# Two-layer graph convolution with batch norm and capacity-limited mixture-of-experts feed-forward

A Trainium2 kernel in raw Bass, and a series of changes to it. Each change is traced through the code, then its result is given.

VectorE normalises the node rows in seven groups, TensorE and ScalarE push them through a two-matrix layer, and SP stores the result as a message table in HBM. Pool gathers messages by source node, TensorE multiplies each chunk by a weighted selection matrix, and VectorE adds the windows into `agg_h`; batch-norm coefficients follow, and all of this but the row normalisation runs twice. A residual, a second row normalisation and a gate assign each node to an expert slot, rows are scattered to `slot_in`, the experts run from two alternating weight buffers, and Pool gathers each node's row back, which `combine` weights and adds to `x_rows`. Every engine has its own instruction stream, and all order between them, as well as reuse of a buffer on one engine, is made by counting semaphores.

## The inputs

The reference program's inputs, by name, type and shape:

~~~text
x: float32 [3125, 256]
src: int32 [53125]
dst: int32 [53125]
edge_weight: float32 [53125]
L0_gnn_c1_w1: float32 [256, 256]
L0_gnn_c1_b1: float32 [256]
L0_gnn_c1_w2: float32 [256, 256]
L0_gnn_c1_b2: float32 [256]
L0_gnn_c1_g: float32 [256]
L0_gnn_c1_b: float32 [256]
L0_gnn_bn1_g: float32 [256]
L0_gnn_bn1_b: float32 [256]
L0_gnn_c2_w1: float32 [256, 256]
L0_gnn_c2_b1: float32 [256]
L0_gnn_c2_w2: float32 [256, 256]
L0_gnn_c2_b2: float32 [256]
L0_gnn_c2_g: float32 [256]
L0_gnn_c2_b: float32 [256]
L0_gnn_bn2_g: float32 [256]
L0_gnn_bn2_b: float32 [256]
L0_ffn_gate_w: float32 [256, 8]
L0_ffn_gate_b: float32 [8]
L0_ffn_w1: float32 [8, 256, 1024]
L0_ffn_b1: float32 [8, 1024]
L0_ffn_w2: float32 [8, 1024, 256]
L0_ffn_b2: float32 [8, 256]
~~~

## The kernel

This version passes the check below. Parts that the changes do not touch are left out, as marked.

~~~python
from contextlib import ExitStack
import concourse.bass as bass
from concourse import mybir
P = 128
ALU = mybir.AluOpType
ACT = mybir.ActivationFunctionType
F32 = mybir.dt.float32
I32 = mybir.dt.int32
U32 = mybir.dt.uint32
AX_X = mybir.AxisListType.X
AX_XY = mybir.AxisListType.XY
RMAX = bass.bass_isa.ReduceOp.max
EPS = 1e-5
FLT_MAX = 3.4028234663852886e38
CAPACITY_FACTOR = 1.25
VECTORS = ["c1_b1", "c1_b2", "c1_g", "c1_b", "bn1_g", "bn1_b", "c2_b1", "c2_b2", "c2_g", "c2_b", "bn2_g", "bn2_b"]
def gnn_moe_kernel(nc, x, src, dst, edge_weight, vectors, c1_w1, c1_w2, c2_w1, c2_w2,
                   gate_w, gate_b, ffn_w1, ffn_b1, ffn_w2, ffn_b2, out):
    N, C = x.shape
    E = src.shape[0]
    NE = gate_w.shape[1]
    FF = ffn_w1.shape[2]
    H = C // P
    KF = FF // P
    NT = -(-N // P)
    TAIL = N - (NT - 1) * P
    GT = 4
    GN = GT * P
    NG = (NT - 1) // GT
    LAST = NG
    CAP = -(-int(CAPACITY_FACTOR * N * 4) // (4 * NE))
    SLOTS = -(-CAP // P) * P
    ST = SLOTS // P
    NC_ = -(-E // P)
    ROWB = 4
    ROWQ = NC_ // ROWB
    U = 16
    ROUNDS = NC_ // U
    LOOK = 4
    SR = 8
    WR = 8
    NWIN = NT
    NA = N - 1 + P
    TW = NC_ + U
    assert H == 2 and NT == NG * GT + 1 and NC_ == ROWB * ROWQ and ROUNDS * U == NC_ and ROWQ <= P
    assert CAP == 489 and NWIN * P <= NA and (E - (NC_ - 1) * P) > 0 and NG == 6
    EDGE_TAIL = E - (NC_ - 1) * P
    def tiles_of(g):
        return 1 if isinstance(g, int) and g == LAST else GT
    def rows_of(g):
        return TAIL if isinstance(g, int) and g == LAST else P
    def cols_of(g):
        return TAIL if isinstance(g, int) and g == LAST else GN
    with ExitStack() as ctx:
        def sb(name, shape, dt=F32):
            return ctx.enter_context(nc.sbuf_tensor(name, shape, dt))
        def sem(name):
            return ctx.enter_context(nc.semaphore(name))
        table = nc.dram_tensor("msg_table", (N, C), F32, kind="Internal").ap()
        slot_in = nc.dram_tensor("slot_in", (NE * SLOTS, C), F32, kind="Internal").ap()
        slot_out = nc.dram_tensor("slot_out", (NE * SLOTS, C), F32, kind="Internal").ap()
# ... lines 62 to 115 left out
        wide_f = wring[:, 1, 0:NWIN * P]
        hmid = [t[:, 0:KF * CAP].rearrange("p (f n) -> p f n", f=KF) for t in (agg, xT)]
        w1e = [wring[:, q, 0:H * FF].rearrange("p (h f) -> p h f", h=H) for q in range(2)]
        w2e = [wring[:, q, H * FF:H * FF + KF * C].rearrange("p (k c) -> p k c", k=KF) for q in range(2)]
        b2b = stage[:, :, :, :].rearrange("p a b c -> p (a b) c")
        zero_rows = xlT[:, :, :].rearrange("p h n -> p (h n)").rearrange("p (s c) -> p s c", c=C)
        flat = msgs[:, :, :].rearrange("p u c -> p (u c)")
        xe = [msgs[:, ST * q:ST * q + ST, :] for q in range(2)]
        y_sb = [msgs[:, ST * (2 + q):ST * (3 + q), :] for q in range(2)]
        xeT = sel[:, :, :].rearrange("p (h s) c -> p h (s c)", h=H)
        er = [flat[0:ROWQ, 512 * i:512 * i + 512].rearrange("q (b p) -> q b p", b=ROWB) for i in range(7)]
        esrc_i, edst_i = er[0].bitcast(I32), er[1].bitcast(I32)
        esrc_f, edst_f, erel_f, ew_f = er[2], er[3], er[4], er[5]
        bank = [ctx.enter_context(nc.psum_tensor(f"bank{i}", [P, 512], F32)) for i in range(8)]
        consts_made = sem("consts_made")
        rank_made = sem("rank_made")
        edge_pad = sem("edge_pad")
        edges_loaded = sem("edges_loaded")
        params_loaded = sem("params_loaded")
        edge_step = sem("edge_step")
        viol_all = sem("viol_all")
        edge_turned = sem("edge_turned")
        tables_made = sem("tables_made")
        params_turned = sem("params_turned")
        params_made = sem("params_made")
        pool_passed = sem("pool_passed")
        pe_passed = sem("pe_passed")
        dve_passed = sem("dve_passed")
        x_loaded = [sem(f"x_loaded{i}") for i in range(2)]
        ln_step = sem("ln_step")
        var_ready = sem("var_ready")
        sd_ready = sem("sd_ready")
        ln_ready = sem("ln_ready")
        xt_turned = sem("xt_turned")
        in_ready = sem("in_ready")
        h_summed = sem("h_summed")
        h_ready = sem("h_ready")
        g_summed = sem("g_summed")
        g_ready = sem("g_ready")
        g_stored = [sem(f"g_stored{i}") for i in range(2)]
# ... lines 156 to 165 left out
        gen_win_added = sem("gen_win_added")
        agg_done = sem("agg_done")
        bn_step = sem("bn_step")
        bn_var = sem("bn_var")
# ... lines 170 to 205 left out
        def group_rows(ap, g):
            if isinstance(g, int) and g == LAST:
                return ap[LAST * GN:N, :].rearrange("(t p) c -> p t c", t=1)
            return ap[bass.ds(g * GN, GN), :].rearrange("(t p) c -> p t c", p=P)
        def groups(eng, body, start=0):
            pairs = (NG - start) // 2
            with eng.Fori(0, pairs) as i:
                for q in range(2):
                    body(i * 2 + (start + q), (start + q) % 2)
            for g in range(start + 2 * pairs, NG + 1):
                body(g, g % 2)
        @block.sync
        def _(sp):
            full = (ROWB - 1) * ROWQ * P
            for ap, to in ((src, esrc_i), (dst, edst_i), (edge_weight, ew_f)):
                if to is ew_f:
                    sp.wait_ge(edge_pad, 1)
                sp.dma_start(to[:, 0:ROWB - 1, :], ap[0:full].rearrange("(b q p) -> q b p", p=P, q=ROWQ)
                             ).then_inc(edges_loaded, 16)
                sp.dma_start(to[0:ROWQ - 1, ROWB - 1, :], ap[full:(NC_ - 1) * P].rearrange("(q p) -> q p", p=P)
                             ).then_inc(edges_loaded, 16)
                if to is ew_f:
                    sp.dma_start(to[ROWQ - 1:ROWQ, ROWB - 1, P - EDGE_TAIL:P],
                                 ap[(NC_ - 1) * P:E].rearrange("(q p) -> q p", q=1)).then_inc(edges_loaded, 16)
                else:
                    sp.dma_start(to[ROWQ - 1:ROWQ, ROWB - 1, :], ap[E - P:E].rearrange("(q p) -> q p", q=1)
                                 ).then_inc(edges_loaded, 16)
            def load_x(g, q):
                if not isinstance(g, int) or g >= 2:
                    sp.wait_ge(x_loaded[q], (g // 2) * 16 if isinstance(g, int) else (g - q) * 8)
                n, r = tiles_of(g), rows_of(g)
                sp.dma_start(x_rows[0:r, bass.ds(g * GT, n), :], group_rows(x, g)).then_inc(x_loaded[q], 16)
            for g in range(NG + 1):
                load_x(g, g % 2)
            def store_rows(layer):
                def body(g, q):
                    sp.wait_ge(g_ready, g + (layer * (NG + 1) + 1))
                    n, r = tiles_of(g), rows_of(g)
                    sp.dma_start(group_rows(table, g), stage[0:r, q, 0:n, :]).then_inc(g_stored[q], 16)
                return body
            groups(sp, store_rows(0))
            def load_expert(e, q):
                sp.dma_start(w1e[q], ffn_w1[bass.ds(e, 1), :, :].rearrange("e (h p) f -> p (e h) f", p=P)
                             ).then_inc(w_loaded[q], 16)
                sp.dma_start(w2e[q], ffn_w2[bass.ds(e, 1), :, :].rearrange("e (k p) c -> p (e k) c", p=P)
                             ).then_inc(w_loaded[q], 16)
            load_expert(0, 0)
            sp.wait_ge(zeros_made, 1)
            for e in range(NE):
                sp.dma_start(slot_in[e * SLOTS:(e + 1) * SLOTS, :].rearrange("(t p) c -> p t c", p=P), zero_rows
                             ).then_inc(slots_zeroed, 16)
            for e in range(0, NE, ST):
                sp.dma_start(slot_out.rearrange("(e s) c -> s e c", e=NE)[CAP:SLOTS, e:e + ST, :],
                             zero_rows[0:SLOTS - CAP, :, :]).then_inc(slots_zeroed, 16)
            groups(sp, store_rows(1))
            sp.wait_ge(agg_done, 2)
            load_expert(1, 1)
            for q in range(2):
                sp.wait_ge(g_stored[q], 16 * (NG + 2 if q == 0 else NG))
            sp.dma_start(b2b, ffn_b2.rearrange("(o e) c -> o e c", o=1).broadcast_to([P, NE, C])).then_inc(b2_loaded, 16)
            for k in range(GT):
                sp.wait_ge(dispatched[k], 16 * (NG + (1 if k == 0 else 0)))
            def load_slots(e, q):
                sp.dma_start(xe[q], slot_in[bass.ds(e * SLOTS, SLOTS), :].rearrange("(t p) c -> p t c", p=P)
                             ).then_inc(xe_loaded[q], 16)
            def store_slots(e, q):
                sp.wait_ge(y_ready, e + 1)
                sp.dma_start(slot_out[bass.ds(e * SLOTS, (ST - 1) * P), :].rearrange("(t p) c -> p t c", p=P),
                             y_sb[q][:, 0:ST - 1, :]).then_inc(y_stored[q], 16)
                sp.dma_start(slot_out[bass.ds(e * SLOTS + (ST - 1) * P, CAP - (ST - 1) * P), :],
                             y_sb[q][0:CAP - (ST - 1) * P, ST - 1, :]).then_inc(y_stored[q], 16)
            load_slots(0, 0)
            load_slots(1, 1)
            with sp.Fori(0, NE // 2 - 1) as i:
                for q in range(2):
                    e = i * 2 + q
# ... lines 282 to 286 left out
            def store_out(t, k, r):
                sp.wait_ge(out_ready, t + 1)
                sp.dma_start(out[bass.ds(t * P, r), :], x_rows[0:r, t, :] if isinstance(t, int)
                             else x_rows[0:r, bass.ds(t, 1), :].rearrange("p o c -> p (o c)")).then_inc(out_stored[k], 16)
            with sp.Fori(0, NG) as i:
                for k in range(GT):
                    store_out(i * GT + k, k, P)
            store_out(NT - 1, 0, TAIL)
            for k in range(GT):
                sp.wait_ge(out_stored[k], 16 * (NG + (1 if k == 0 else 0)))
            for q in range(2):
                sp.wait_ge(g_stored[q], 16 * (NG + 2 if q == 0 else NG))
                sp.wait_ge(y_stored[q], 32 * (NE // 2))
            sp.wait_ge(slots_zeroed, 16 * (NE + NE // ST))
        @block.gpsimd
        def _(pool):
            pool.memset(ew_f, 0.0).then_inc(edge_pad, 1)
            pool.iota(iota_w[:, :], pattern=[[1, P]], base=0, channel_multiplier=0,
                      allow_small_or_imprecise_dtypes=True).then_inc(consts_made, 1)
            pool.memset(ident[:, :], 0.0).then_inc(consts_made, 1)
            pool.memset(tri[:, :], 1.0).then_inc(consts_made, 1)
            pool.memset(ones[:, :], 1.0).then_inc(consts_made, 1)
            pool.wait_ge(consts_made, 4)
# ... lines 310 to 319 left out
            pool.wait_ge(edge_step, 7)
            pool.partition_all_reduce(viol[0:ROWQ, 3:4], viol[0:ROWQ, 2:3], ROWQ, RMAX).then_inc(viol_all, 1)
            for layer in range(2):
                if layer:
# ... lines 324 to 330 left out
                                       ).then_inc(agg_init, 1)
                pool.wait_ge(g_stored[0], 16 * (NG // 2 + 1) * (layer + 1))
                pool.wait_ge(g_stored[1], 16 * (NG // 2) * (layer + 1))
                def round_(i, first):
                    for k in range(U):
                        if k % (U // 2) == 0:
                            pool.wait_ge(idx_ready, i * 2 + (2 * ROUNDS * layer + k // (U // 2) + 1))
                        if not first:
                            pool.wait_ge(msg_used, i * U + (layer * NC_ + k + 1 - U))
                        pool.sem_inc(pool_passed, 1)
                        pool.indirect_dma_start(msgs[:, k, :], None, table,
                                                bass.IndirectOffsetOnAxis(ap=idx_slots[:, k:k + 1], axis=0)
                                                ).then_inc(gathered[k], 16)
                round_(0, layer == 0)
                with pool.Fori(1, ROUNDS) as i:
                    round_(i, False)
            pool.wait_ge(slots_ready, 1)
            pool.wait_ge(slots_zeroed, 16 * (NE + NE // ST))
            for t in range(NT):
                k, r = t % GT, P if t < NT - 1 else TAIL
                if t >= GT:
                    pool.wait_ge(dispatched[k], 16 * (t // GT))
                pool.indirect_dma_start(slot_in, bass.IndirectOffsetOnAxis(ap=slot_s[0:r, t:t + 1], axis=0),
                                        rows2_t[0:r, t, :], None, bounds_check=NE * SLOTS - 1, oob_is_err=False
                                        ).then_inc(dispatched[k], 16)
            for q in range(2):
                pool.wait_ge(y_stored[q], 32 * (NE // 2))
            for t in range(NT):
                k, r = t % GT, P if t < NT - 1 else TAIL
                if t >= GT:
                    pool.wait_ge(out_ready, t - GT + 1)
                pool.indirect_dma_start(rows2_t[0:r, k, :], None, slot_out,
                                        bass.IndirectOffsetOnAxis(ap=slot_g[0:r, t:t + 1], axis=0)
                                        ).then_inc(back[k], 16)
        @block.scalar
        def _(act):
# ... lines 367 to 378 left out
            def root(g, base):
                n, r = tiles_of(g), rows_of(g)
                act.wait_ge(var_ready, g + (base + 1))
                act.activation(sd[0:r, 0:n], veps[0:r, 0:n], ACT.Sqrt).then_inc(sd_ready, 1)
            def table_group(layer, pre):
                def body(g, q):
                    c = cols_of(g)
                    seen = layer * (NG + 1)
                    if layer == 0:
                        pre(g)
                        act.wait_ge(xt_turned, g + 1)
                        for h in range(H):
                            last = act.copy(xT_h[:, h, bass.ds(g * GN, c)], bank[h][:, 0:c])
                        last.then_inc(in_ready, 1)
                    else:
                        for h in range(H):
                            last = act.activation(x2T[:, h, bass.ds(g * GN, c)], agg_h[:, h, bass.ds(g * GN, c)],
                                                  ACT.Relu, bias=coefB[:, 1, h:h + 1], scale=coefA[:, 1, h:h + 1])
                        last.then_inc(in_ready, 1)
                    act.wait_ge(h_summed, g + (seen + 1))
                    for h in range(H):
                        col = (6 * layer) * H + h
                        last = act.activation(hT[:, h, 0:c], bank[2 + h][:, 0:c], ACT.Relu, bias=pcol[:, col:col + 1])
                    last.then_inc(h_ready, 1)
                return body
            act.wait_ge(params_made, 2)
            root(0, 0)
            def pre(g):
                if isinstance(g, int):
                    if g < LAST:
                        root(g + 1, 0)
                else:
                    root(g + 1, 0)
            body0 = table_group(0, pre)
            with act.Fori(0, NG // 2 - 1) as i:
                for q in range(2):
                    body0(i * 2 + q, q)
            for g in range(NG - 2, NG + 1):
                body0(g, g % 2)
            for layer in range(2):
                def round_(i, first):
                    for half in range(2):
                        if not first:
                            act.wait_ge(msg_used, i * U + (layer * NC_ + (half + 1) * (U // 2) - U))
                        act.copy(idx_slots[:, half * (U // 2):(half + 1) * (U // 2)],
                                 src_t[:, bass.ds(i * U + half * (U // 2), U // 2)]).then_inc(idx_ready, 1)
                if layer == 0:
                    act.wait_ge(tables_made, 3)
                round_(0, layer == 0)
                with act.Fori(1, ROUNDS) as i:
                    round_(i, False)
                def bn_root(n):
                    act.wait_ge(bn_var, n + 1)
                    act.activation(bsd[:, :], bve[:, :], ACT.Sqrt).then_inc(bn_sd, 1)
                bn_root(2 * layer)
                act.wait_ge(bn_coef, 2 * layer + 1)
                def apply(g, q):
                    c = cols_of(g)
                    for h in range(H):
                        last = act.activation(agg_h[:, h, bass.ds(g * GN, c)], agg_h[:, h, bass.ds(g * GN, c)], ACT.Relu,
                                              bias=coefB[:, 2 * layer, h:h + 1], scale=coefA[:, 2 * layer, h:h + 1])
                    last.then_inc(bn_applied, 1)
# ... lines 441 to 446 left out
            def relu_o(g, q):
                c = cols_of(g)
                act.wait_ge(z_ready, g + 1)
                for h in range(H):
                    last = act.activation(agg_h[:, h, bass.ds(g * GN, c)], agg_h[:, h, bass.ds(g * GN, c)], ACT.Relu,
                                          bias=coefB[:, 3, h:h + 1])
                last.then_inc(o_ready, 1)
            groups(act, relu_o)
            def gate(g, q):
                n, r, c = tiles_of(g), rows_of(g), cols_of(g)
                root(g, NG + 1)
                act.wait_ge(xl_turned, g + 1)
                for h in range(H):
                    last = act.copy(xlT[:, h, 0:c], bank[h][:, 0:c])
                last.then_inc(xlT_ready, 1)
                act.wait_ge(gated, g + 1)
                act.copy(logit[0:r, bass.ds(g * GT, n), :],
                         bank[6][0:r, 0:n * NE].rearrange("p (t e) -> p t e", e=NE)).then_inc(logits_ready, 1)
            act.wait_ge(rank_made, 2)
            act.wait_ge(slots_zeroed, 16 * (NE + NE // ST))
            groups(act, gate)
            act.wait_ge(rt_shift, 1)
            act.activation(rt[:, 1, :, :], rt[:, 0, :, :], ACT.Exp).then_inc(rt_exp, 1)
            def expert(e, q):
                act.wait_ge(xe_turned, e + 1)
                for h in range(H):
                    last = act.copy(xeT[:, h, :], bank[h][:, :])
                last.then_inc(xeT_ready, 1)
                for f in range(KF):
                    act.wait_ge(mid_summed, e * KF + f + 1)
                    act.activation(hmid[q][:, f, :], bank[2 + f % 4][:, 0:CAP], ACT.Relu,
                                   bias=b1col[:, bass.ds(e * KF + f, 1)]).then_inc(mid_ready, 1)
            with act.Fori(0, NE // 2) as i:
                for q in range(2):
                    expert(i * 2 + q, q)
        @block.tensor
        def _(pe):
# ... lines 484 to 488 left out
            def turn_rows(g, ready, count):
                n, r = tiles_of(g), rows_of(g)
                pe.wait_ge(ready, count)
                for h in range(H):
                    for k in range(n):
                        last = pe.transpose(bank[h][:, k * P:k * P + r], rows_at(g, k, h, r), ident[0:r, 0:r])
                return last
            def rows_at(g, k, h, r):
                return rows2[0:r, bass.ds((g * GT + k) * C + h * P, P)]
            def table_group(layer):
                def body(g, q):
                    n, r, c = tiles_of(g), rows_of(g), cols_of(g)
                    seen = layer * (NG + 1)
                    pe.wait_ge(in_ready, g + (seen + 1))
                    source = xT_h if layer == 0 else x2T
                    if layer or not isinstance(g, int) or g:
                        pe.wait_ge(h_ready, g + seen)
                    for m in range(H):
                        for h in range(H):
# ... lines 508 to 510 left out
                    if layer == 0 and not (isinstance(g, int) and g == LAST):
                        turn_rows(g + 1, ln_ready, g + 2).then_inc(xt_turned, 1)
                    pe.wait_ge(h_ready, g + (seen + 1))
                    if layer or not isinstance(g, int) or g:
                        pe.wait_ge(g_ready, g + seen)
                    for k in range(n):
                        for h in range(H):
                            last = pe.matmul(bank[4 + k // 2][0:r, (k % 2) * C:(k % 2 + 1) * C], hT[:, h, k * P:k * P + r],
                                             gw2[:, layer, h, :], start=(h == 0), stop=(h == H - 1))
                    last.then_inc(g_summed, 1)
                return body
            turn_rows(0, ln_ready, 1).then_inc(xt_turned, 1)
# ... lines 523 to 529 left out
            last.then_inc(edge_turned, 1)
            pe.wait_ge(tables_made, 3)
            slow = pe.value_load(flag[0:1, 0:1], min_val=0, max_val=1)
            for layer in range(2):
                if layer:
                    groups(pe, table_group(1))
                with pe.If(slow == 0):
                    def round_(i, first):
                        for k in range(U):
                            pe.wait_ge(gathered[k], i * 16 + (layer * ROUNDS * 16 + 16))
                            pe.wait_ge(sel_ready, i * U + (layer * (NC_ + LOOK) + k + 1))
                            if not first or k >= WR:
                                pe.wait_ge(win_added, i * U + (layer * NC_ + k + 1 - WR))
                            for h in range(H):
                                last = pe.matmul(bank[k % WR][:, h * P:(h + 1) * P], msgs[:, k, h * P:(h + 1) * P],
                                                 sel[:, k % SR, :], start=True, stop=True)
                            last.then_inc(msg_used, 1)
                    round_(0, layer == 0)
                    with pe.Fori(1, ROUNDS) as i:
                        round_(i, False)
                with pe.Else():
                    with pe.Fori(0, ROUNDS) as i:
                        for k in range(U):
                            pe.wait_ge(gathered[k], i * 16 + (layer * ROUNDS * 16 + 16))
                            pe.sem_inc(pe_passed, 1)
                            with pe.Fori(0, NWIN) as w:
                                pe.wait_ge(gen_sel_ready, (i * U + (layer * NC_ + k)) * NWIN + w + 1)
                                for h in range(H):
                                    last = pe.matmul(bank[0][:, h * P:(h + 1) * P], msgs[:, k, h * P:(h + 1) * P],
                                                     sel[:, 0, :], start=True, stop=True)
                                last.then_inc(gen_win_summed, 1)
            def turn_o(g):
                n, r = tiles_of(g), rows_of(g)
                pe.wait_ge(o_ready, g + 1)
                if not isinstance(g, int) or g:
                    pe.wait_ge(x1_ready, g)
                for k in range(n):
                    for h in range(H):
                        last = pe.transpose(bank[4 + k // 2][0:r, (k % 2) * C + h * P:(k % 2) * C + (h + 1) * P],
                                            agg_h[:, h, bass.ds(g * GN + k * P, r)], ident[:, :])
                last.then_inc(o_turned, 1)
            def gate(g, q):
                n, r = tiles_of(g), rows_of(g)
                if not (isinstance(g, int) and g == LAST):
                    turn_o(g + 1)
                if not isinstance(g, int) or g:
                    pe.wait_ge(xlT_ready, g)
                turn_rows(g, ln_ready, g + (NG + 2)).then_inc(xl_turned, 1)
                pe.wait_ge(xlT_ready, g + 1)
                if not isinstance(g, int) or g:
                    pe.wait_ge(logits_ready, g)
                for k in range(n):
# ... lines 582 to 597 left out
            def turn_slots(e, q, count):
                pe.wait_ge(xe_loaded[q], count)
                for h in range(H):
                    for s in range(ST):
                        last = pe.transpose(bank[h][:, s * P:(s + 1) * P], xe[q][:, s, h * P:(h + 1) * P], ident[:, :])
                last.then_inc(xe_turned, 1)
            def mid(e, q, i):
                pe.wait_ge(xeT_ready, e + 1)
                pe.wait_ge(w_loaded[q], i * 32 + 32)
                for f in range(KF):
                    if not isinstance(e, int) or e or f >= 4:
                        pe.wait_ge(mid_ready, e * KF + (f - 3))
                    for h in range(H):
                        last = pe.matmul(bank[2 + f % 4][:, 0:CAP], w1e[q][:, h, f * P:(f + 1) * P],
                                         xeT[:, h, 0:CAP], start=(h == 0), stop=(h == H - 1))
                    last.then_inc(mid_summed, 1)
            def y(e, q):
                pe.wait_ge(mid_ready, e * KF + KF)
                if not isinstance(e, int) or e:
                    pe.wait_ge(y_ready, e)
                for s in range(ST):
                    m = min(P, CAP - s * P)
                    for f in range(KF):
                        last = pe.matmul(bank[6 + s // 2][0:m, (s % 2) * C:(s % 2 + 1) * C],
                                         hmid[q][:, f, s * P:s * P + m], w2e[q][:, f, :],
                                         start=(f == 0), stop=(f == KF - 1))
                last.then_inc(y_summed, 1)
# ... lines 625 to 627 left out
            y(0, 0)
            with pe.Fori(0, NE // 2 - 1) as i:
                mid(i * 2 + 1, 1, i)
                turn_slots(i * 2 + 2, 0, i * 16 + 32)
# ... lines 632 to 638 left out
        def _(dve):
            def steps(s, start=0):
                count = [start]
                def then(ins):
                    count[0] += 1
                    ins.then_inc(s, 1)
                    dve.wait_ge(s, count[0])
                return then
            ln_count = [0]
            def normed(g, source_wait, base):
                n, r = tiles_of(g), rows_of(g)
                source_wait()
                dve.sem_inc(dve_passed, 1)
                for k in range(n):
                    last = dve.bn_stats(lnst[0:r, k, :], x_rows[0:r, bass.ds(g * GT + k, 1), :].rearrange("p o c -> p (o c)"))
                last.then_inc(ln_step, 1)
                step = g * 3 + base * 3
                dve.wait_ge(ln_step, step + 1)
                dve.sem_inc(dve_passed, 1)
                for k in range(n):
                    last = dve.bn_aggr(mv[0:r, k, :], lnst[0:r, k, :])
                last.then_inc(ln_step, 1)
                dve.wait_ge(ln_step, step + 2)
                dve.tensor_scalar(veps[0:r, 0:n], mv[0:r, 0:n, 1], EPS, None, ALU.add).then_inc(var_ready, 1)
                dve.wait_ge(sd_ready, g + (base + 1))
                dve.reciprocal(rstd[0:r, 0:n], sd[0:r, 0:n]).then_inc(ln_step, 1)
                dve.wait_ge(ln_step, step + 3)
                for k in range(n):
                    last = dve.tensor_scalar(rows2[0:r, bass.ds((g * GT + k) * C, C)],
                                             x_rows[0:r, bass.ds(g * GT + k, 1), :].rearrange("p o c -> p (o c)"),
                                             mv[0:r, k, 0:1], rstd[0:r, k:k + 1], ALU.subtract, ALU.mult)
                last.then_inc(ln_ready, 1)
            def norm_x(g, q):
                def wait():
                    dve.wait_ge(x_loaded[q], (g // 2) * 16 + 16 if isinstance(g, int) else (g - q) * 8 + 16)
                normed(g, wait, 0)
            def stage_rows(layer, g, q):
                n, r = tiles_of(g), rows_of(g)
                seen = layer * (NG + 1)
                dve.wait_ge(g_summed, g + (seen + 1))
                if layer or not isinstance(g, int) or g >= 2:
                    before = layer * (NG // 2 + (1 if q == 0 else 0)) * 16
                    dve.wait_ge(g_stored[q], (g // 2) * 16 + before if isinstance(g, int) else (g - q) * 8 + before)
                if n == 1:
                    last = dve.tensor_copy(stage[0:r, q, 0, :], bank[4][0:r, 0:C])
                else:
                    for b in range(2):
                        last = dve.tensor_copy(stage[:, q, 2 * b:2 * b + 2, :],
                                               bank[4 + b][:, :].rearrange("p (t c) -> p t c", t=2))
                last.then_inc(g_ready, 1)
            dve.memset(rel_t[:, NC_:TW], 0.0)
            dve.memset(wgt_t[:, NC_:TW], 0.0)
            dve.wait_ge(edges_loaded, 16 * 9)
            edge = steps(edge_step)
            edge(dve.tensor_copy(esrc_f, esrc_i))
            edge(dve.tensor_copy(edst_f, edst_i))
            edge(dve.tensor_tensor(erel_f, edst_f, edst_f[:, :, 0:1].broadcast_to([ROWQ, ROWB, P]), ALU.subtract))
            edge(dve.tensor_reduce(viol[0:ROWQ, 0:1], erel_f, AX_XY, ALU.max))
            edge(dve.tensor_reduce(viol[0:ROWQ, 1:2], erel_f, AX_XY, ALU.min))
            edge(dve.tensor_scalar(viol[0:ROWQ, 1:2], viol[0:ROWQ, 1:2], -1.0, float(P - 1), ALU.mult, ALU.add))
            edge(dve.tensor_tensor(viol[0:ROWQ, 2:3], viol[0:ROWQ, 0:1], viol[0:ROWQ, 1:2], ALU.max))
            norm_x(0, 0)
            for g in range(NG + 1):
                if g < LAST:
                    norm_x(g + 1, (g + 1) % 2)
                stage_rows(0, g, g % 2)
            dve.wait_ge(edge_turned, 1)
            dve.tensor_copy(src_t[:, 0:NC_], bank[6][:, 0:NC_])
            dve.tensor_copy(dst_t[:, 0:NC_], bank[7][:, 0:NC_])
            dve.tensor_copy(rel_t[:, 0:NC_], bank[0][:, 0:NC_])
            dve.tensor_copy(wgt_t[:, 0:NC_], bank[1][:, 0:NC_]).then_inc(tables_made, 1)
            dve.tensor_copy(base_i[0:1, 0:NC_], bank[7][0:1, 0:NC_]).then_inc(tables_made, 1)
            dve.wait_ge(viol_all, 1)
            dve.tensor_scalar(flag[0:1, 0:1], viol[0:1, 3:4], float(P - 1), None, ALU.is_gt).then_inc(tables_made, 1)
            dve.wait_ge(tables_made, 3)
            dve.wait_ge(wide_made, 1)
            slow = dve.value_load(flag[0:1, 0:1], min_val=0, max_val=1)
            def bn_coefficients(n, gamma, beta, count):
                bn = steps(bn_step, count)
                for h in range(H):
                    last = dve.bn_aggr(bmv[:, h, :], stats[:, h, :, :])
                bn(last)
                dve.tensor_scalar(bve[:, :], bmv[:, :, 1], EPS, None, ALU.add).then_inc(bn_var, 1)
                dve.wait_ge(bn_sd, n + 1)
                bn(dve.reciprocal(brs[:, :], bsd[:, :]))
                bn(dve.tensor_tensor(coefA[:, n, :], brs[:, :], pcol[:, H * gamma:H * gamma + H], ALU.mult))
                bn(dve.tensor_tensor(bma[:, :], bmv[:, :, 0], coefA[:, n, :], ALU.mult))
                dve.tensor_tensor(coefB[:, n, :], pcol[:, H * beta:H * beta + H], bma[:, :], ALU.subtract
                                  ).then_inc(bn_coef, 1)
            for layer in range(2):
# ... lines 729 to 731 left out
                with dve.If(slow == 0):
                    def build(n, s):
                        dve.tensor_scalar(sel[:, s, :], iota_w[:, :], rel_t[:, bass.ds(n, 1)], wgt_t[:, bass.ds(n, 1)],
                                          ALU.is_equal, ALU.mult).then_inc(sel_ready, 1)
                    def add(n, k, first):
                        at = dve.value_load(base_i[0:1, bass.ds(n, 1)], min_val=0, max_val=N - 1)
                        dve.wait_ge(msg_used, n + (layer * NC_ + 1))
                        if not first:
                            dve.wait_ge(win_added, n + layer * NC_)
                        dve.tensor_tensor(agg_h[:, :, bass.ds(at, P)], agg_h[:, :, bass.ds(at, P)],
                                          bank[k % WR][:, 0:H * P].rearrange("p (h n) -> p h n", h=H), ALU.add
                                          ).then_inc(win_added, 1)
                    for n in range(LOOK):
                        build(n, n)
                    def round_(i, first):
                        for k in range(U):
                            add(i * U + k, k, first and k == 0)
                            build(i * U + (k + LOOK), (k + LOOK) % SR)
# ... lines 750 to 752 left out
                    dve.wait_ge(win_added, NC_ * (layer + 1))
                with dve.Else():
                    with dve.Fori(0, ROUNDS * U) as n:
                        with dve.Fori(0, NWIN) as w:
                            dve.tensor_scalar(sel[:, 0, :], wide_f[:, bass.ds(w * P, P)], dst_t[:, bass.ds(n, 1)],
                                              wgt_t[:, bass.ds(n, 1)], ALU.is_equal, ALU.mult).then_inc(gen_sel_ready, 1)
# ... lines 759 to 764 left out
                def stat(g, q):
                    c = cols_of(g)
                    for h in range(H):
                        last = dve.bn_stats(stats[:, h, bass.ds(g, 1), :].rearrange("p o s -> p (o s)"),
                                            agg_h[:, h, bass.ds(g * GN, c)])
                    return last
                def stat_raw(g, q):
                    last = stat(g, q)
                    if isinstance(g, int) and g == LAST:
                        last.then_inc(agg_done, 1)
                groups(dve, stat_raw)
                dve.wait_ge(agg_done, layer + 1)
                bn_coefficients(2 * layer, 6 * layer + 2, 6 * layer + 3, 8 * layer)
                def stat_applied(g, q):
                    dve.wait_ge(bn_applied, g + (layer * (NG + 1) + 1))
                    dve.sem_inc(dve_passed, 1)
                    last = stat(g, q)
                    if isinstance(g, int) and g == LAST:
                        last.then_inc(stats_done, 1)
                dve.wait_ge(agg_done, layer + 1)
                groups(dve, stat_applied)
                dve.wait_ge(stats_done, layer + 1)
                bn_coefficients(2 * layer + 1, 6 * layer + 4, 6 * layer + 5, 8 * layer + 4)
            dve.wait_ge(bn_coef, 4)
            def add_residual(g, q):
                c = cols_of(g)
                for h in range(H):
                    cols = bass.ds(g * GN, c)
                    last = dve.scalar_tensor_tensor(agg_h[:, h, cols], agg_h[:, h, cols], coefA[:, 3, h:h + 1],
                                                    xT_h[:, h, cols], ALU.mult, ALU.add)
                last.then_inc(z_ready, 1)
            groups(dve, add_residual)
            def to_rows(g, q):
                n, r = tiles_of(g), rows_of(g)
                dve.wait_ge(o_turned, g + 1)
                if n == 1:
                    last = dve.tensor_tensor(x_rows[0:r, g * GT, :], x_rows[0:r, g * GT, :], bank[4][0:r, 0:C], ALU.add)
                else:
                    for b in range(2):
                        rows = x_rows[:, bass.ds(g * GT + 2 * b, 2), :]
                        last = dve.tensor_tensor(rows, rows, bank[4 + b][:, :].rearrange("p (t c) -> p t c", t=2), ALU.add)
                last.then_inc(x1_ready, 1)
                normed(g, lambda: dve.wait_ge(x1_ready, g + 1), NG + 1)
# ... lines 808 to 812 left out
            def spread(v):
                return v.unsqueeze(2).broadcast_to([P, NT, NE])
# ... lines 815 to 839 left out
            rs(dve.tensor_scalar(pos, pos, -1.0, None, ALU.add))
            rs(dve.tensor_scalar(kept, pos, float(CAP), None, ALU.is_lt))
            rs(dve.tensor_tensor(wt, prob, kept, ALU.mult))
            rs(dve.tensor_scalar(kept, kept, -float(NE * SLOTS), float(NE * SLOTS), ALU.mult, ALU.add))
            rs(dve.scalar_tensor_tensor(base, idx, float(SLOTS), pos, ALU.mult, ALU.add))
            rs(dve.tensor_tensor(base, base, kept, ALU.add))
            rs(dve.tensor_copy(slot_s[:, :], base))
            rs(dve.tensor_scalar(pos, pos, float(CAP - 1), 0.0, ALU.min, ALU.max))
            rs(dve.scalar_tensor_tensor(base, idx, float(SLOTS), pos, ALU.mult, ALU.add))
            dve.tensor_copy(slot_g[:, :], base).then_inc(slots_ready, 1)
            dve.wait_ge(b2_loaded, 16)
            def expert(e, q, i, first):
                dve.wait_ge(y_summed, e + 1)
                if not first:
                    dve.wait_ge(y_stored[q], i * 32)
                for s in range(ST):
                    m = min(P, CAP - s * P)
                    last = dve.tensor_tensor(y_sb[q][0:m, s, :], bank[6 + s // 2][0:m, (s % 2) * C:(s % 2 + 1) * C],
                                             b2b[0:m, bass.ds(e, 1), :].rearrange("p o c -> p (o c)"), ALU.add)
                last.then_inc(y_ready, 1)
            for q in range(2):
                expert(q, q, 0, True)
            with dve.Fori(1, NE // 2) as i:
                for q in range(2):
                    expert(i * 2 + q, q, i, False)
            yv, f, mask = (rows2_t[:, GT * (1 + i), :] for i in range(3))
            fa = rows2_t[:, GT * 4, :]
            def combine(t, k, r, i):
                dve.wait_ge(back[k], i * 16 + 16)
                got = rows2_t[0:r, k, :]
                row = x_rows[0:r, bass.ds(t, 1), :].rearrange("p o c -> p (o c)")
                dve.tensor_scalar(yv[0:r, :], got, wt[0:r, bass.ds(t, 1)], None, ALU.mult).then_inc(cb_step, 1)
                dve.wait_ge(cb_step, t * 4 + 1)
                dve.tensor_scalar(fa[0:r, :], yv[0:r, :], 0.0, 1e4, ALU.max, ALU.min)
                dve.tensor_scalar(f[0:r, :], yv[0:r, :], 0.0, -1e4, ALU.min, ALU.max).then_inc(cb_step, 1)
                dve.wait_ge(cb_step, t * 4 + 2)
                dve.tensor_tensor(f[0:r, :], f[0:r, :], fa[0:r, :], ALU.add)
                dve.tensor_tensor(mask[0:r, :], yv[0:r, :], yv[0:r, :], ALU.subtract).then_inc(cb_step, 1)
                dve.wait_ge(cb_step, t * 4 + 3)
                dve.sem_inc(dve_passed, 1)
                dve.copy_predicated(yv[0:r, :], mask[0:r, :].bitcast(I32), f[0:r, :]).then_inc(cb_step, 1)
                dve.wait_ge(cb_step, t * 4 + 4)
                dve.tensor_tensor(row, row, yv[0:r, :], ALU.add).then_inc(out_ready, 1)
                dve.wait_ge(out_ready, t + 1)
            with dve.Fori(0, NG) as i:
                for k in range(GT):
                    combine(i * GT + k, k, P, i)
            combine(NT - 1, 0, TAIL, NG)
_INS = ["x", "src", "dst", "edge_weight"]
_GNN = "L0_gnn_"
_WEIGHTS = ["L0_gnn_c1_w1", "L0_gnn_c1_w2", "L0_gnn_c2_w1", "L0_gnn_c2_w2", "L0_ffn_gate_w", "L0_ffn_gate_b",
            "L0_ffn_w1", "L0_ffn_b1", "L0_ffn_w2", "L0_ffn_b2"]
def kernel(**inputs):
    import numpy as _np
    import concourse.bacc as _bacc
    from concourse import mybir as _mybir
    from concourse.bass_utils import run_bass_kernel_spmd as _run
    nc = _bacc.Bacc("TRN2", target_bir_lowering=False, num_devices=1)
    arrays = {}
    def give(name):
        a = _np.ascontiguousarray(inputs[name])
        arrays[f"in_{name}"] = a
        return nc.dram_tensor(f"in_{name}", a.shape, _mybir.dt.from_np(a.dtype), kind="ExternalInput").ap()
# ... lines 903 to 905 left out
    out = nc.dram_tensor("out_rows", inputs["x"].shape, F32, kind="ExternalOutput").ap()
# ... lines 907 to 910 left out
~~~

## The check

Each version is built for the chip and then run in the instruction-level simulator with its race detector on. The run must end, and the outputs must be finite and agree with the reference within bounds. A version can fail by a data race (a PSUM bank conflict among them), a semaphore race, a deadlock, NaN or inf, wrong values, a read of memory that it has not written, or a refusal by the build. The simulator fills memory that was never written with NaN and refuses most reads of bytes that still belong to an earlier tile.

## Change 1, to the kernel above

~~~diff
--- before.py
+++ after.py
@@ -777,11 +777,9 @@
                 bn_coefficients(2 * layer, 6 * layer + 2, 6 * layer + 3, 8 * layer)
                 def stat_applied(g, q):
                     dve.wait_ge(bn_applied, g + (layer * (NG + 1) + 1))
-                    dve.sem_inc(dve_passed, 1)
                     last = stat(g, q)
                     if isinstance(g, int) and g == LAST:
                         last.then_inc(stats_done, 1)
-                dve.wait_ge(agg_done, layer + 1)
                 groups(dve, stat_applied)
                 dve.wait_ge(stats_done, layer + 1)
                 bn_coefficients(2 * layer + 1, 6 * layer + 4, 6 * layer + 5, 8 * layer + 4)
~~~

The change drops the `dve_passed` increment inside `stat_applied` and the second of the two `agg_done` waits, the one just before `groups(dve, stat_applied)`. Two things are to be checked: whether the `bn_applied` wait alone orders each `bn_stats` read of `agg_h` after the writes of `apply`, and whether the `bn_aggr` reads of `stats` finish before `stat_applied` overwrites that buffer.

`apply` on ScalarE makes H = 2 writes of `agg_h` per group and hangs `bn_applied` on the second; ScalarE's queue is strict FIFO, so one increment stands for both writes. With NG + 1 = 7 groups per layer, `dve.wait_ge(bn_applied, g + (layer * (NG + 1) + 1))` asks for 1 to 7 in layer 0 and 8 to 14 in layer 1. It now stands directly ahead of `stat(g, q)`. The increment that went stood after it and waits for nothing, so it never held a `bn_stats` back. Each read follows its group's writes.

The `bn_aggr` reads of `stats` sit in `bn_coefficients`. There `bn(last)` puts a `bn_step` increment on the second of the two and waits for it: count 1 in layer 0, 9 in layer 1. VectorE is strict FIFO too, so that wait covers both reads, and it precedes `groups(dve, stat_applied)`. The deleted `agg_done` wait repeats the count `layer + 1` that VectorE already met before calling `bn_coefficients`. The overwrite of `stats` therefore comes after both reads.

Verdict: it passes the check.

Result: the version passed the check.

## Change 2, to the kernel above

~~~diff
--- before.py
+++ after.py
@@ -396,6 +396,8 @@
                                                   ACT.Relu, bias=coefB[:, 1, h:h + 1], scale=coefA[:, 1, h:h + 1])
                         last.then_inc(in_ready, 1)
                     act.wait_ge(h_summed, g + (seen + 1))
+                    if layer or not isinstance(g, int) or g:
+                        act.wait_ge(g_summed, g + seen)
                     for h in range(H):
                         col = (6 * layer) * H + h
                         last = act.activation(hT[:, h, 0:c], bank[2 + h][:, 0:c], ACT.Relu, bias=pcol[:, col:col + 1])
@@ -698,7 +700,11 @@
             edge(dve.tensor_scalar(viol[0:ROWQ, 1:2], viol[0:ROWQ, 1:2], -1.0, float(P - 1), ALU.mult, ALU.add))
             edge(dve.tensor_tensor(viol[0:ROWQ, 2:3], viol[0:ROWQ, 0:1], viol[0:ROWQ, 1:2], ALU.max))
             norm_x(0, 0)
-            for g in range(NG + 1):
+            with dve.Fori(0, NG // 2 - 1) as i:
+                for q in range(2):
+                    norm_x(i * 2 + q + 1, (q + 1) % 2)
+                    stage_rows(0, i * 2 + q, q)
+            for g in range(NG - 2, NG + 1):
                 if g < LAST:
                     norm_x(g + 1, (g + 1) % 2)
                 stage_rows(0, g, g % 2)
@@ -880,7 +886,6 @@
                 dve.copy_predicated(yv[0:r, :], mask[0:r, :].bitcast(I32), f[0:r, :]).then_inc(cb_step, 1)
                 dve.wait_ge(cb_step, t * 4 + 4)
                 dve.tensor_tensor(row, row, yv[0:r, :], ALU.add).then_inc(out_ready, 1)
-                dve.wait_ge(out_ready, t + 1)
             with dve.Fori(0, NG) as i:
                 for k in range(GT):
                     combine(i * GT + k, k, P, i)
~~~

The change adds a `g_summed` wait before the `hT` writes, rolls most of the first-layer DVE loop into a `Fori`, and drops the closing `out_ready` wait in `combine`. Two things are to be checked: whether the `Fori` gives `norm_x` and `stage_rows` the same groups, buffers and thresholds, and whether the last add has read `yv` before the next `combine` overwrites it.

`dve.Fori(0, NG // 2 - 1)` makes 2 trips over q = 0, 1, so `stage_rows` takes groups 0 to 3 and `norm_x` groups 1 to 4; `range(NG - 2, NG + 1)` then starts at 4. For a looped g, `norm_x` waits for `(g - q) * 8 + 16`: group 2i + 1 asks 16i + 16 and group 2i + 2 asks 16i + 32, equal to `(g // 2) * 16 + 16`. `stage_rows` asks 16i of `g_stored[q]`. Groups, buffers and thresholds match.

`combine` ends with an add that reads `yv`, row 4 of `rows2_t`. The wait before it, `cb_step` at 4t + 4, covers `copy_predicated` but not the add. The next call waits for `back[k]` and writes `yv`. For t = 1 Pool issues that gather without any `out_ready` wait, because `t >= GT` is false. Nothing ties the write of t = 1 to the read of t = 0.

In the Trainium skill's "VectorE: DVE Perf Modes", the flush after an op delays the next one, but a next op that is not held starts earlier, so queue order does not settle it; the race detector requires a semaphore.

Verdict: it fails with a data race.

Result: the version failed with a data race.

~~~text
RaceCondition: Single-core race (core 0)
WRITE(rows2) without proper synchronization with prior op READ(rows2) which is DVE instruction #2077, but this WRITE is only synchronized with DVE instructions through #2076.
Prior Instruction I-6099 : DVE TensorTensor out=[dt.float32@x_rows_set:R[DVE_tmp_6104][[6400, 128], [1, 256]]] in=[dt.float32@x_rows_set:R[DVE_tmp_6104][[6400, 128], [1, 256]], dt.float32@rows2_set+1024:[[6400, 128], [1, 256]]] op=AluOpType.add  update:S[out_ready]++1
[cut]
~~~

## Change 3, on top of change 1

~~~diff
--- before.py
+++ after.py
@@ -138,9 +138,6 @@
         tables_made = sem("tables_made")
         params_turned = sem("params_turned")
         params_made = sem("params_made")
-        pool_passed = sem("pool_passed")
-        pe_passed = sem("pe_passed")
-        dve_passed = sem("dve_passed")
         x_loaded = [sem(f"x_loaded{i}") for i in range(2)]
         ln_step = sem("ln_step")
         var_ready = sem("var_ready")
@@ -254,9 +251,6 @@
             for e in range(NE):
                 sp.dma_start(slot_in[e * SLOTS:(e + 1) * SLOTS, :].rearrange("(t p) c -> p t c", p=P), zero_rows
                              ).then_inc(slots_zeroed, 16)
-            for e in range(0, NE, ST):
-                sp.dma_start(slot_out.rearrange("(e s) c -> s e c", e=NE)[CAP:SLOTS, e:e + ST, :],
-                             zero_rows[0:SLOTS - CAP, :, :]).then_inc(slots_zeroed, 16)
             groups(sp, store_rows(1))
             sp.wait_ge(agg_done, 2)
             load_expert(1, 1)
@@ -297,7 +291,7 @@
             for q in range(2):
                 sp.wait_ge(g_stored[q], 16 * (NG + 2 if q == 0 else NG))
                 sp.wait_ge(y_stored[q], 32 * (NE // 2))
-            sp.wait_ge(slots_zeroed, 16 * (NE + NE // ST))
+            sp.wait_ge(slots_zeroed, 16 * NE)
         @block.gpsimd
         def _(pool):
             pool.memset(ew_f, 0.0).then_inc(edge_pad, 1)
@@ -337,7 +331,7 @@
                             pool.wait_ge(idx_ready, i * 2 + (2 * ROUNDS * layer + k // (U // 2) + 1))
                         if not first:
                             pool.wait_ge(msg_used, i * U + (layer * NC_ + k + 1 - U))
-                        pool.sem_inc(pool_passed, 1)
+                        pool.wait_ge(viol_all, 1)
                         pool.indirect_dma_start(msgs[:, k, :], None, table,
                                                 bass.IndirectOffsetOnAxis(ap=idx_slots[:, k:k + 1], axis=0)
                                                 ).then_inc(gathered[k], 16)
@@ -345,7 +339,7 @@
                 with pool.Fori(1, ROUNDS) as i:
                     round_(i, False)
             pool.wait_ge(slots_ready, 1)
-            pool.wait_ge(slots_zeroed, 16 * (NE + NE // ST))
+            pool.wait_ge(slots_zeroed, 16 * NE)
             for t in range(NT):
                 k, r = t % GT, P if t < NT - 1 else TAIL
                 if t >= GT:
@@ -396,6 +390,8 @@
                                                   ACT.Relu, bias=coefB[:, 1, h:h + 1], scale=coefA[:, 1, h:h + 1])
                         last.then_inc(in_ready, 1)
                     act.wait_ge(h_summed, g + (seen + 1))
+                    if layer or not isinstance(g, int) or g:
+                        act.wait_ge(g_summed, g + seen)
                     for h in range(H):
                         col = (6 * layer) * H + h
                         last = act.activation(hT[:, h, 0:c], bank[2 + h][:, 0:c], ACT.Relu, bias=pcol[:, col:col + 1])
@@ -463,7 +459,7 @@
                 act.copy(logit[0:r, bass.ds(g * GT, n), :],
                          bank[6][0:r, 0:n * NE].rearrange("p (t e) -> p t e", e=NE)).then_inc(logits_ready, 1)
             act.wait_ge(rank_made, 2)
-            act.wait_ge(slots_zeroed, 16 * (NE + NE // ST))
+            act.wait_ge(slots_zeroed, 16 * NE)
             groups(act, gate)
             act.wait_ge(rt_shift, 1)
             act.activation(rt[:, 1, :, :], rt[:, 0, :, :], ACT.Exp).then_inc(rt_exp, 1)
@@ -551,7 +547,7 @@
                     with pe.Fori(0, ROUNDS) as i:
                         for k in range(U):
                             pe.wait_ge(gathered[k], i * 16 + (layer * ROUNDS * 16 + 16))
-                            pe.sem_inc(pe_passed, 1)
+                            pe.wait_ge(tables_made, 3)
                             with pe.Fori(0, NWIN) as w:
                                 pe.wait_ge(gen_sel_ready, (i * U + (layer * NC_ + k)) * NWIN + w + 1)
                                 for h in range(H):
@@ -648,13 +644,13 @@
             def normed(g, source_wait, base):
                 n, r = tiles_of(g), rows_of(g)
                 source_wait()
-                dve.sem_inc(dve_passed, 1)
+                dve.wait_ge(edges_loaded, 16 * 9)
                 for k in range(n):
                     last = dve.bn_stats(lnst[0:r, k, :], x_rows[0:r, bass.ds(g * GT + k, 1), :].rearrange("p o c -> p (o c)"))
                 last.then_inc(ln_step, 1)
                 step = g * 3 + base * 3
                 dve.wait_ge(ln_step, step + 1)
-                dve.sem_inc(dve_passed, 1)
+                dve.wait_ge(edges_loaded, 16 * 9)
                 for k in range(n):
                     last = dve.bn_aggr(mv[0:r, k, :], lnst[0:r, k, :])
                 last.then_inc(ln_step, 1)
@@ -698,7 +694,11 @@
             edge(dve.tensor_scalar(viol[0:ROWQ, 1:2], viol[0:ROWQ, 1:2], -1.0, float(P - 1), ALU.mult, ALU.add))
             edge(dve.tensor_tensor(viol[0:ROWQ, 2:3], viol[0:ROWQ, 0:1], viol[0:ROWQ, 1:2], ALU.max))
             norm_x(0, 0)
-            for g in range(NG + 1):
+            with dve.Fori(0, NG // 2 - 1) as i:
+                for q in range(2):
+                    norm_x(i * 2 + q + 1, (q + 1) % 2)
+                    stage_rows(0, i * 2 + q, q)
+            for g in range(NG - 2, NG + 1):
                 if g < LAST:
                     norm_x(g + 1, (g + 1) % 2)
                 stage_rows(0, g, g % 2)
@@ -777,9 +777,11 @@
                 bn_coefficients(2 * layer, 6 * layer + 2, 6 * layer + 3, 8 * layer)
                 def stat_applied(g, q):
                     dve.wait_ge(bn_applied, g + (layer * (NG + 1) + 1))
+                    dve.wait_ge(agg_done, layer + 1)
                     last = stat(g, q)
                     if isinstance(g, int) and g == LAST:
                         last.then_inc(stats_done, 1)
+                dve.wait_ge(agg_done, layer + 1)
                 groups(dve, stat_applied)
                 dve.wait_ge(stats_done, layer + 1)
                 bn_coefficients(2 * layer + 1, 6 * layer + 4, 6 * layer + 5, 8 * layer + 4)
@@ -874,11 +876,10 @@
                 dve.tensor_tensor(f[0:r, :], f[0:r, :], fa[0:r, :], ALU.add)
                 dve.tensor_tensor(mask[0:r, :], yv[0:r, :], yv[0:r, :], ALU.subtract).then_inc(cb_step, 1)
                 dve.wait_ge(cb_step, t * 4 + 3)
-                dve.sem_inc(dve_passed, 1)
+                dve.wait_ge(b2_loaded, 16)
                 dve.copy_predicated(yv[0:r, :], mask[0:r, :].bitcast(I32), f[0:r, :]).then_inc(cb_step, 1)
                 dve.wait_ge(cb_step, t * 4 + 4)
                 dve.tensor_tensor(row, row, yv[0:r, :], ALU.add).then_inc(out_ready, 1)
-                dve.wait_ge(out_ready, t + 1)
             with dve.Fori(0, NG) as i:
                 for k in range(GT):
                     combine(i * GT + k, k, P, i)
~~~

The change stops zeroing the spare rows of `slot_out`, replaces the `*_passed` increments with waits, adds a `g_summed` wait, rolls a DVE loop, and drops the `out_ready` wait in `combine`. Two things are to be checked: whether every `slot_out` row gathered through `slot_g` is written by `store_slots`, and whether the last add reads `yv` before the next `combine` overwrites it.

`slot_g` is `idx` times SLOTS = 512 plus `pos`, and `pos` is clipped to 0 and `CAP - 1` = 488. `store_slots` writes `(ST - 1) * P` = 384 rows of an expert, then `CAP - (ST - 1) * P` = 105 more: rows 0 to 488. Pool's wait for `32 * (NE // 2)` on each `y_stored[q]` is two DMAs of 16 for every expert of that parity. Rows 489 to 511 lie outside the clip, so every gathered row has been written.

In `combine`, `row` plus `yv` is the last instruction, and it raises `out_ready` to t + 1. VectorE's preceding wait, `cb_step` at `t * 4 + 4`, was met by `copy_predicated`. VectorE then enters the next `combine`, whose only wait before `dve.tensor_scalar(yv[0:r, :], got` is `back[k]`. Pool's gathers for t = 1, 2, 3 skip the `out_ready` wait, so `back[1]` can be full while the add of t = 0 is open.

That write of `yv` in `rows2_t` is unordered against the add's read. The race detector does not accept the order of VectorE's queue in place of a semaphore.

Verdict: it fails with a data race.

Result: the version failed with a data race.

~~~text
RaceCondition: Single-core race (core 0)
WRITE(rows2) without proper synchronization with prior op READ(rows2) which is DVE instruction #2077, but this WRITE is only synchronized with DVE instructions through #2076.
Prior Instruction I-6097 : DVE TensorTensor out=[dt.float32@x_rows_set:R[DVE_tmp_6102][[6400, 128], [1, 256]]] in=[dt.float32@x_rows_set:R[DVE_tmp_6102][[6400, 128], [1, 256]], dt.float32@rows2_set+1024:[[6400, 128], [1, 256]]] op=AluOpType.add  update:S[out_ready]++1
[cut]
~~~

## Change 4, to the kernel above

~~~diff
--- before.py
+++ after.py
@@ -463,7 +463,7 @@
                 act.copy(logit[0:r, bass.ds(g * GT, n), :],
                          bank[6][0:r, 0:n * NE].rearrange("p (t e) -> p t e", e=NE)).then_inc(logits_ready, 1)
             act.wait_ge(rank_made, 2)
-            act.wait_ge(slots_zeroed, 16 * (NE + NE // ST))
+            act.wait_ge(slots_zeroed, 16 * NE)
             groups(act, gate)
             act.wait_ge(rt_shift, 1)
             act.activation(rt[:, 1, :, :], rt[:, 0, :, :], ACT.Exp).then_inc(rt_exp, 1)
@@ -551,7 +551,6 @@
                     with pe.Fori(0, ROUNDS) as i:
                         for k in range(U):
                             pe.wait_ge(gathered[k], i * 16 + (layer * ROUNDS * 16 + 16))
-                            pe.sem_inc(pe_passed, 1)
                             with pe.Fori(0, NWIN) as w:
                                 pe.wait_ge(gen_sel_ready, (i * U + (layer * NC_ + k)) * NWIN + w + 1)
                                 for h in range(H):
~~~

The change lowers ScalarE's `slots_zeroed` threshold before `gate` to `16 * NE` and removes the `pe_passed` increment from the slow path. Two things are to be checked: whether every DMA reading `zero_rows` has finished when `gate` first writes `xlT`, and whether the slow-path matmuls stay ordered after `gathered[k]` and `gen_sel_ready` with no instruction between those waits.

SP issues NE = 8 fills of `slot_in` and NE // ST = 2 of `slot_out`, all reading `zero_rows`, a view of `xlT`. Each adds 16, 160 in all, so a count of 128 can be met with reads still open. The stores of `store_rows(1)` follow on the same SP queue; those of groups 0 to 5 span 128 partitions and use all 16 engines. The Trainium skill's "DMA: Bandwidth & Descriptors" states that when a later descriptor on one engine's queue completes, earlier ones have finished reading. Pool waits for 128 and 96 on `g_stored` before layer 1's gathers. PE's matmuls need `gathered[k]`, and ScalarE's layer-1 `round_` waits, from i = 1 on, for `msg_used` at NC_ + 8 and above before it reaches `gate`. The reads are over by then.

In the slow path PE meets `gathered[k]` once per chunk, then `gen_sel_ready` at each of NWIN = 25 windows. Both waits stand in PE's own stream ahead of the matmuls. The deleted increment stood between them and waits for nothing, so both orders remain.

Verdict: it passes the check.

Result: the version passed the check.

## Change 5, on top of change 1

~~~diff
--- before.py
+++ after.py
@@ -396,6 +396,8 @@
                                                   ACT.Relu, bias=coefB[:, 1, h:h + 1], scale=coefA[:, 1, h:h + 1])
                         last.then_inc(in_ready, 1)
                     act.wait_ge(h_summed, g + (seen + 1))
+                    if layer or not isinstance(g, int) or g:
+                        act.wait_ge(g_summed, g + seen)
                     for h in range(H):
                         col = (6 * layer) * H + h
                         last = act.activation(hT[:, h, 0:c], bank[2 + h][:, 0:c], ACT.Relu, bias=pcol[:, col:col + 1])
@@ -698,7 +700,11 @@
             edge(dve.tensor_scalar(viol[0:ROWQ, 1:2], viol[0:ROWQ, 1:2], -1.0, float(P - 1), ALU.mult, ALU.add))
             edge(dve.tensor_tensor(viol[0:ROWQ, 2:3], viol[0:ROWQ, 0:1], viol[0:ROWQ, 1:2], ALU.max))
             norm_x(0, 0)
-            for g in range(NG + 1):
+            with dve.Fori(0, NG // 2 - 1) as i:
+                for q in range(2):
+                    norm_x(i * 2 + q + 1, (q + 1) % 2)
+                    stage_rows(0, i * 2 + q, q)
+            for g in range(NG - 2, NG + 1):
                 if g < LAST:
                     norm_x(g + 1, (g + 1) % 2)
                 stage_rows(0, g, g % 2)
@@ -777,6 +783,7 @@
                 bn_coefficients(2 * layer, 6 * layer + 2, 6 * layer + 3, 8 * layer)
                 def stat_applied(g, q):
                     dve.wait_ge(bn_applied, g + (layer * (NG + 1) + 1))
+                    dve.sem_inc(dve_passed, 1)
                     last = stat(g, q)
                     if isinstance(g, int) and g == LAST:
                         last.then_inc(stats_done, 1)
@@ -874,11 +881,9 @@
                 dve.tensor_tensor(f[0:r, :], f[0:r, :], fa[0:r, :], ALU.add)
                 dve.tensor_tensor(mask[0:r, :], yv[0:r, :], yv[0:r, :], ALU.subtract).then_inc(cb_step, 1)
                 dve.wait_ge(cb_step, t * 4 + 3)
-                dve.sem_inc(dve_passed, 1)
                 dve.copy_predicated(yv[0:r, :], mask[0:r, :].bitcast(I32), f[0:r, :]).then_inc(cb_step, 1)
                 dve.wait_ge(cb_step, t * 4 + 4)
                 dve.tensor_tensor(row, row, yv[0:r, :], ALU.add).then_inc(out_ready, 1)
-                dve.wait_ge(out_ready, t + 1)
             with dve.Fori(0, NG) as i:
                 for k in range(GT):
                     combine(i * GT + k, k, P, i)
~~~

The change adds a `g_summed` wait, rolls a DVE loop, restores the `dve_passed` increment in `stat_applied`, and removes that increment and the `out_ready` wait from `combine`. Two things are to be checked: whether `copy_predicated` starts only once `f` and `mask` are complete under the `cb_step` wait alone, and whether the last add reads `yv` before the next `combine` overwrites it.

Each `combine` raises `cb_step` four times: on the `yv` product, on the clamp into `f`, on `mask`, and on `copy_predicated`. The add of `fa` into `f` carries no increment, but it stands ahead of the `mask` subtraction on VectorE's strict FIFO queue, and that subtraction makes count 4t + 3. `dve.wait_ge(cb_step, t * 4 + 3)` therefore covers both operands. The deleted `dve.sem_inc(dve_passed, 1)` came after this wait and held nothing, so `copy_predicated` starts with `f` and `mask` complete.

The closing add reads `yv` and raises `out_ready`, and VectorE goes straight into the next call. Its one wait there before the product, `back[k]`, reports Pool's gather into row k of `rows2_t`; Pool asks for `out_ready` only from t = GT = 4 on, and then only `t - GT + 1`. So at t = 1 the product is written into `yv` with the add of t = 0 covered by no wait.

The Trainium skill's "VectorE: DVE Perf Modes" says that a next op which is not held starts before the pipe has emptied, so queue order does not settle it; the detector demands a semaphore.

Verdict: it fails with a data race.

Result: the version failed with a data race.

~~~text
RaceCondition: Single-core race (core 0)
WRITE(rows2) without proper synchronization with prior op READ(rows2) which is DVE instruction #2077, but this WRITE is only synchronized with DVE instructions through #2076.
Prior Instruction I-6096 : DVE TensorTensor out=[dt.float32@x_rows_set:R[DVE_tmp_6101][[6400, 128], [1, 256]]] in=[dt.float32@x_rows_set:R[DVE_tmp_6101][[6400, 128], [1, 256]], dt.float32@rows2_set+1024:[[6400, 128], [1, 256]]] op=AluOpType.add  update:S[out_ready]++1
[cut]
~~~
